# Decoder layer: attention, FP8-style context mixing, shared and routed expert feed-forward

A Trainium2 kernel in Tile, and a series of changes to it. Each change is traced through the code, then its result is given.

The kernel walks the attention steps of each batch in Python and fills the gaps with generators held in `jobs`, which emit projections, layer norms, quantised products and routing. `Fill` picks a job by its due step, its `after` keys and a clock counted in `HALF`, and a generator that yields a negative number or a tuple goes back to the list until its wait is over. TensorE accumulates into PSUM tags `sp`, `av` and `mm`, ScalarE and VectorE evacuate them, GpSimd scales and scatters rows, and weights and rows arrive by DMA. The order in which the generators emit code fixes the order in which tiles of one tag take slots, and tracked dependencies order each read after its write. A tail loop mixes the shared expert with the last jobs, and the routed experts and the gathers follow.

## The inputs

The reference program's inputs, by name, type and shape:

~~~text
x: float32 [4, 512, 512]
ctx_2048: float32 [4, 512, 512]
L0_attn_wq: float32 [512, 2048]
L0_attn_wk: float32 [512, 512]
L0_attn_wv: float32 [512, 512]
L0_attn_wo: float32 [2048, 512]
L0_ffn_Wg: float32 [512, 8]
L0_ffn_W1: float32 [8, 512, 704]
L0_ffn_W3: float32 [8, 512, 704]
L0_ffn_W2: float32 [8, 704, 512]
L0_ffn_sw1: float32 [512, 704]
L0_ffn_sw3: float32 [512, 704]
L0_ffn_sw2: float32 [704, 512]
~~~

## The kernel

This version passes the check below. Parts that the changes do not touch are left out, as marked.

~~~python
from contextlib import ExitStack
import concourse.bass as bass
import concourse.tile as tile
from concourse import bass_isa, mybir
from concourse._compat import with_exitstack
from concourse.masks import make_identity
F32 = mybir.dt.float32
I32 = mybir.dt.int32
AF = mybir.ActivationFunctionType
ALU = mybir.AluOpType
AX = mybir.AxisListType
P = 128
LN_EPS = 1e-5
FP8_MAX = 448.0
ACT_EPS = 1e-4
W_EPS = 1e-6
BIG = 1e30
@with_exitstack
def decoder_layer(
    ctx: ExitStack,
    tc: tile.TileContext,
    x: bass.AP,
# ... lines 23 to 36 left out
):
    nc = tc.nc
    B, T, D = x.shape
    HD = 64
    NQ = wq.shape[1] // HD
    E, _, H = W1.shape
    NT = B * T // P
    TB = T // P
    KC = D // P
    NG = NQ // 8
    CAP = B * T // E
    CT = CAP // P
    HCH = [(s, min(P, H - s)) for s in range(0, H, P)]
    NHC = len(HCH)
    WSLOT = 2 * KC * H + NHC * D
# ... lines 52 to 54 left out
    HH = HD // 2
    SPB = 10 * NG
    const = ctx.enter_context(tc.tile_pool(name="const", bufs=1))
    dram = ctx.enter_context(
        tc.tile_pool(name="dram", bufs=1, space=bass.MemoryType.DRAM)
    )
    psum = ctx.enter_context(
        tc.tile_pool(name="psum", bufs=1, space=bass.MemoryType.PSUM)
    )
    ctx.enter_context(tc.manual_schedule())
    def space(name, side):
        c = ExitStack()
        return c, c.enter_context(tc.tile_pool(name=name, bufs=1, side=side))
# ... lines 68 to 72 left out
    xd = dram.tile([E * CAP + B * T, D], F32, name="xd")
    oe = dram.tile([E * CAP, D], F32, name="oe")
    x2 = dram.tile([B * T, D], F32, name="x2")
    h3d = dram.tile([B, P, KC, T], F32, name="h3d")
    rrd = dram.tile([B * NG, 32, P], F32, name="rrd")
    def bank(tag, name, dt=F32):
        bufs = {"sp": 4, "av": 1, "mm": 3}[tag]
        return psum.tile([P, 512], dt, tag=tag, bufs=bufs, name=name)
    accs, wts = {}, {}
    def load_x(b):
        accs[b] = accp.tile([P, TB, D], F32, tag="acc", bufs=2, name=f"acc_{b}")
        nc.sync.dma_start(
            out=accs[b], in_=xf[b * T : (b + 1) * T, :].rearrange("(i p) d -> p i d", p=P)
        )
    def load_q(b, a):
        w = pj.tile([P, KC, 512], F32, tag="wq", bufs=2, name=f"wq_{b}_{a}")
        nc.sync.dma_start(
            out=w, in_=wq[:, a * 512 : (a + 1) * 512].rearrange("(k p) n -> p k n", p=P)
        )
        wts["q", a] = w
    def tile_v(b):
        return pj.tile([P, KC, 512], F32, tag="wq", bufs=2, name=f"wv_{b}")
    def load_v(b):
        w = wts["v0"] if b == 0 else tile_v(b)
        nc.sync.dma_start(out=w, in_=wv.rearrange("(k p) n -> p k n", p=P))
        wts["v"] = w
    def load_k(b, a):
        w = pj.tile([P, KC, P], F32, tag="wk", bufs=2, name=f"wk_{b}_{a}")
        nc.sync.dma_start(
            out=w, in_=wk[:, a * P : (a + 1) * P].rearrange("(k p) n -> p k n", p=P)
        )
        wts["k", a] = w
    def load_o(b, a):
        w = am2.tile([P, 4, D], F32, tag="wo", name=f"wo_{b}_{a}")
        nc.sync.dma_start(
            out=w, in_=wo[a * 512 : (a + 1) * 512, :].rearrange("(r p) n -> p r n", p=P)
        )
        wts["o", a] = w
    rows = {}
    def load_h(b):
        for j in range(TB):
            i = b * TB + j
            rows[b, j] = pj.tile([P, D], F32, tag="h", bufs=4, name=f"h_{b}_{j}")
            nc.sync.dma_start(out=rows[b, j], in_=xf[i * P : (i + 1) * P, :])
    load_h(0)
    ident = const.tile([P, P], F32, name="ident")
    make_identity(nc, ident)
    ident_b = const.tile([P, P], BF16, name="ident_b")
    nc.gpsimd.tensor_copy(ident_b, ident)
    warm = const.tile([P, 1], F32, name="warm")
    nc.scalar.activation(warm, ident[:, 0:1], AF.Exp)
    def spin(n, name):
        pt = bank("sp", f"spin_{name}")
        for j in range(n):
            nc.tensor.transpose(pt[:, 0:P], ident, ident)
    spin(40, "a")
    mask = const.tile([P, T], F32, name="mask")
    nc.gpsimd.memset(mask, 0.0)
    nc.gpsimd.affine_select(
        out=mask[:, T - P : T],
        in_=mask[:, T - P : T],
# ... lines 134 to 138 left out
    )
    rp = am1.tile([P, TB, 4, HD], F32, tag="pT", bufs=2, name="rp")
    nc.sync.dma_start(out=rp, in_=rope.rearrange("(i p) c d -> p i c d", p=P))
    wts["v0"] = tile_v(0)
    load_k(0, 0)
    load_q(0, 0)
    load_v(0)
    ones = const.tile([P, P], F32, name="ones")
    nc.gpsimd.memset(ones, 1.0)
    tri = const.tile([P, P], F32, name="tri")
    nc.gpsimd.affine_select(
        out=tri,
        in_=ones,
# ... lines 152 to 157 left out
    ie_i = const.tile([P, E], I32, name="ie_i")
    nc.gpsimd.iota(ie_i, pattern=[[1, E]], base=-E, channel_multiplier=0)
    ie = const.tile([P, E], F32, name="ie")
    nc.gpsimd.tensor_copy(ie, ie_i)
    spill_i = const.tile([P, NT], I32, name="spill_i")
    nc.gpsimd.iota(spill_i, pattern=[[P, NT]], base=E * CAP, channel_multiplier=1)
    spill = const.tile([P, NT], F32, name="spill")
    nc.gpsimd.tensor_copy(spill, spill_i)
    gk = const.tile([P, NT], F32, name="gk")
    gidx = const.tile([P, NT], I32, name="gidx")
    counts = [const.tile([P, E], F32, name=f"count_{b}") for b in range(B)]
    nc.gpsimd.memset(counts[0], 0.0)
    wg_sb = const.tile([P, KC, E], F32, name="wg_sb")
    nc.sync.dma_start(out=wg_sb, in_=Wg.rearrange("(k p) e -> p k e", p=P))
    def ln_mean_var(row, mv, name):
        st = const.tile([P, 6], F32, tag="st", bufs=4, name=f"st_{name}")
        nc.vector.bn_stats(out=st, in_=row)
        nc.vector.bn_aggr(out=mv, in_=st)
    def ln_tile(tag, b):
        return const.tile([P, TB, 2], F32, tag=f"mv{tag}", name=f"mv{tag}_{b}")
    def ln_root(mv, tag, name):
        n = mv.shape[1]
        def t(key):
            return const.tile([P, n], F32, tag=f"{key}{tag}", bufs=2, name=f"{key}{tag}_{name}")
# ... lines 182 to 187 left out
        for _ in range(4):
            nc.vector.tensor_tensor(r0, ve, rs, ALU.mult)
            nc.vector.tensor_tensor(r0, r0, rs, ALU.mult)
            nc.vector.scalar_tensor_tensor(rs, r0, 1.5, rs, ALU.add, ALU.mult)
        return rs
    def ln_apply(dst, row, mv, rs):
        nc.vector.tensor_scalar(dst, row, mv[:, 0:1], rs, ALU.subtract, ALU.mult)
    def transpose4(src, name):
        pt = bank("mm", name, src.dtype)
        for c in range(4):
            nc.tensor.transpose(
                pt[:, c * P : (c + 1) * P],
                src[:, c * P : (c + 1) * P],
                ident if src.dtype == F32 else ident_b,
            )
        return pt.rearrange("p (c t) -> p c t", c=4)
    hTs, kTs, vs, qTs, aTs, rss, mvs = {}, {}, {}, {}, {}, {}, {}
    over = {}
    def job_hs(b):
        mv = ln_tile("a", b)
        for j in range(TB):
            if b:
                yield "dve", 0, 0.9
            ln_mean_var(rows[b, j], mv[:, j, :], f"a{b}_{j}")
        if b:
            yield "dve", 0, 2.0
        rs = ln_root(mv, "a", b)
        for j in range(TB):
            if b:
                yield "dve", 0, 0.6
            ln_apply(rows[b, j], rows[b, j], mv[:, j, :], rs[:, j : j + 1])
    def job_h(b):
        hT = pj.tile([P, KC, T], F32, tag="hT", name=f"hT_{b}")
        hTs[b] = hT
        for j in range(TB):
            nc.scalar.copy(
                hT[:, :, j * P : (j + 1) * P], transpose4(rows.pop((b, j)), f"ptr_h_{b}_{j}")
            )
            yield 440
    def rotated(b, w, c0, name):
# ... lines 228 to 237 left out
        t2 = pj.tile([P, T], F32, tag="t2", bufs=2, name=f"t2{name}")
        nc.vector.tensor_tensor(t2, ps, rt[:, 1, :], ALU.mult)
        t1 = am1.tile([P, T], F32, tag="qT", bufs=6, name=f"t1{name}")
        nc.vector.tensor_tensor(t1, ps, rt[:, 0, :], ALU.mult)
        ts = pj.tile([P, T], F32, tag="ts", bufs=2, name=f"ts{name}")
# ... lines 243 to 249 left out
    def job_k(b, a):
        t1 = yield from rotated(b, wts["k", a], 0, f"k_{b}_{a}")
        for g in range(2):
            kT = am1.tile([P, T], F32, tag="kT", bufs=4, name=f"kT_{b}_{2 * a + g}")
            for half in range(2):
                nc.sync.dma_start(
                    out=kT[half * HD : (half + 1) * HD, :], in_=t1[g * HD : (g + 1) * HD, :]
                )
            kTs[b, 2 * a + g] = kT
    def job_q(b, p):
        a, r = divmod(p, 4)
        qTs[b, p] = yield from rotated(b, wts["q", a], r * P, f"q_{b}_{p}")
    def job_v(b, j):
        if j == 0:
            vs[b] = am1.tile([P, TB, D], F32, tag="v", bufs=2, name=f"v_{b}")
        ps = bank("mm", f"psv_{b}_{j}")
        for k in range(KC):
            nc.tensor.matmul(
                ps,
                hTs[b][:, k, j * P : (j + 1) * P],
                wts["v"][:, k, :],
                start=(k == 0),
                stop=(k == KC - 1),
            )
            yield 860
        nc.scalar.copy(vs[b][:, j, :], ps)
    rrbs = {}
    def job_r(b, a):
        rr = am2.tile([P, 32], F32, tag="rr", bufs=2, name=f"rr_{b}_{a}")
        nc.vector.reciprocal(rr, rss[b, a])
        yield -0.6
        pt = bank("mm", f"prr_{b}_{a}")
        nc.tensor.transpose(pt[0:32, 0:P], rr, ident)
        rrT = am2.tile([32, P], F32, tag="rrT", bufs=2, name=f"rrT_{b}_{a}")
        nc.scalar.copy(rrT, pt[0:32, 0:P])
        yield 110
        n = b * NG + a
        nc.sync.dma_start(out=rrd[n], in_=rrT)
        rrb = am2.tile([P, 4, T], F32, tag="rrb", name=f"rrb_{b}_{a}")
        rrbs[b, a] = rrb
        rows = rrd[n].rearrange("(r g i) q -> g r (i q)", r=4, g=2)
        for g in range(2):
            nc.sync.dma_start(
                out=rrb[g * HD : (g + 1) * HD, :, :], in_=rows[g].partition_broadcast(HD)
            )
    def over_sums(b, a, r):
        aT = aTs[b, a][:, r, :]
        nc.gpsimd.tensor_tensor(aT, aT, rrbs[b, a][:, r, :], ALU.mult)
    def job_m(b, a):
        for r in range(3):
            over_sums(b, a, r)
        yield 0
    def job_o(b, a):
        aT = aTs[b, a]
        over_sums(b, a, 3)
        over["rrb", b, a] = work.at
        yield -0.6
        for j in range(TB):
            py = bank("mm", f"py_{b}_{a}_{j}")
            for r in range(4):
                nc.tensor.matmul(
                    py,
                    aT[:, r, j * P : (j + 1) * P],
                    wts["o", a][:, r, :],
                    start=(r == 0),
                    stop=(r == 3),
                )
                yield 860
            nc.vector.tensor_tensor(accs[b][:, j, :], py, accs[b][:, j, :], ALU.add)
    def job_zero():
        zero = pj.tile([P, D], F32, tag="h", bufs=4, name="zero")
        nc.gpsimd.memset(zero, 0.0)
        xz = xd[0 : E * CAP, :].rearrange("(n p) d -> n p d", p=P)
        for n in range(E * CAP // P):
            nc.sync.dma_start(out=xz[n], in_=zero)
        yield 0
    def load(f, *args):
        f(*args)
        yield 0
    def quantize_scale(src, inv, name):
        s3d = src.rearrange("p (k c) -> p k c", k=KC)
        v = bp.tile([P, KC, P], F32, tag="qv", bufs=2, name=f"qv_{name}")
        nc.gpsimd.tensor_tensor(v, s3d, inv.unsqueeze(2).to_broadcast([P, KC, P]), ALU.mult)
        return v
    def quantize_round(v, name):
        m = bp.tile([P, KC, P], F32, tag="qm", name=f"qm_{name}")
        nc.vector.tensor_single_scalar(
            m.bitcast(I32), v.bitcast(I32), 0x7F800000, ALU.bitwise_and
        )
        nc.vector.tensor_scalar(m, m, 2.0**-6, 1.5 * 2.0**20, ALU.max, ALU.mult)
        nc.vector.tensor_tensor(v, v, m, ALU.add)
        q = bp.tile([P, D], BF16, tag="qq", bufs=3, name=f"qq_{name}")
        nc.vector.tensor_tensor(q.rearrange("p (k c) -> p k c", k=KC), v, m, ALU.subtract)
        return q
    def block_max(am, src):
        nc.vector.tensor_reduce(
            am,
            src.rearrange("p (k c) -> p k c", k=KC),
            AX.X,
            ALU.max,
            apply_absolute_value=True,
        )
    def block_scales(amax, eps, n, name, tag):
        safe = const.tile([P, n], F32, tag=f"sf{tag}", bufs=2, name=f"sf_{name}")
        nc.vector.tensor_scalar_max(safe, amax, eps)
        inv = const.tile([P, n], F32, tag=f"iv{tag}", bufs=2, name=f"iv_{name}")
        nc.vector.reciprocal(inv, safe)
        nc.vector.tensor_scalar_mul(inv, inv, FP8_MAX)
        nc.vector.tensor_scalar_mul(safe, safe, 1.0 / FP8_MAX)
        return inv, safe
    cTs = {}
    def pace(b):
        return 1 if b < B - 1 else 0.5
    cscales = {}
    def job_cs(b):
        cw = bp.tile([P, TB, D], F32, tag="h3", name=f"cw_{b}")
        nc.sync.dma_start(out=cw, in_=ctx_w[b].rearrange("(i p) d -> p i d", p=P))
        yield -2
        am = const.tile([P, TB, KC], F32, tag="cam", name=f"cam_{b}")
        for nt in range(TB):
            yield "dve", 0, 0.7
            block_max(am[:, nt, :], cw[:, nt, :])
        yield -1
        n = TB * KC
        pt = bank("mm", f"pam_{b}")
        nc.tensor.transpose(pt[0:n, 0:P], am.rearrange("p i k -> p (i k)"), ident)
        mx = const.tile([n, 1], F32, tag="cmx", name=f"cmx_{b}")
        nc.vector.tensor_reduce(mx, pt[0:n, 0:P], AX.X, ALU.max)
        dg = const.tile([n, n], F32, tag="cdg", name=f"cdg_{b}")
        nc.vector.tensor_scalar_mul(dg, ident[0:n, 0:n], mx)
        yield 110
        yield -1
        pr = bank("mm", f"par_{b}")
        nc.tensor.matmul(pr[:, 0:n], ones[0:n, :], dg, start=True, stop=True)
        cscales[b] = block_scales(pr[:, 0:n], W_EPS, n, f"c{b}", "c")
        yield 110
    def job_c(b):
        cws = {}
        def load_c(nt):
            if nt < TB:
                cws[nt] = bp.tile([P, D], F32, tag="h2", bufs=2, name=f"cw_{b}_{nt}")
                nc.sync.dma_start(out=cws[nt], in_=ctx_w[b, nt * P : (nt + 1) * P, :])
        load_c(0)
        load_c(1)
        yield -1.2
        inv, sc = cscales[b]
        cT = bp.tile([P, KC, T], BF16, tag="cT", name=f"cT_{b}")
        cTs[b] = cT, sc
        def turn(nt):
            nc.scalar.copy(
                cT[:, :, nt * P : (nt + 1) * P], transpose4(qs[nt], f"ptr_c_{b}_{nt}")
            )
        qs, vs = [], []
        def scaled(nt):
            ks = slice(nt * KC, (nt + 1) * KC)
            vs.append(quantize_scale(cws.pop(nt), inv[:, ks], f"c{b}_{nt}"))
            load_c(nt + 2)
        scaled(0)
        for nt in range(TB + 1):
            if nt < TB:
                yield "dve", 0.6, 2.4
                qs.append(quantize_round(vs[nt], f"c{b}_{nt}"))
                if nt < TB - 1:
                    scaled(nt + 1)
            else:
                yield -0.8
            if nt:
                turn(nt - 1)
                yield 220
    def job_s(b):
        acc = accs[b]
        mv = ln_tile("b", b)
        for j in range(TB):
            yield "dve", 0, 0.9
            ln_mean_var(acc[:, j, :], mv[:, j, :], f"b{b}_{j}")
        yield "dve", 0, 2.0
        mvs[b] = mv, ln_root(mv, "b", b)
        yield 0
    def job_t(b, j):
        acc = accs[b]
        mv, rs = mvs[b]
        yield "dve", 0, 1.3
        h = bp.tile([P, D], F32, tag="h2", bufs=2, name=f"h2_{b}_{j}")
        ln_apply(h, acc[:, j, :], mv[:, j, :], rs[:, j : j + 1])
        am = const.tile([P, KC], F32, tag="am", bufs=2, name=f"am_{b}_{j}")
        block_max(am, h)
        yield "dve", 0, 1.4
        inv, sx = block_scales(am, ACT_EPS, KC, f"x{b}_{j}", "x")
        cT, sw = cTs[b]
        sc = const.tile([P, TB, KC], F32, tag="sxw", bufs=2, name=f"sxw_{b}_{j}")
        nc.vector.tensor_tensor(
            sc,
            sw.rearrange("p (n k) -> p n k", n=TB),
            sx.unsqueeze(1).to_broadcast([P, TB, KC]),
            ALU.mult,
        )
        v = quantize_scale(h, inv, f"x{b}_{j}")
        yield "dve", 1 * pace(b), 2.4
        q = quantize_round(v, f"x{b}_{j}")
        yield -1 * pace(b)
        hT = bp.tile([P, KC, P], BF16, tag="h2T", bufs=2, name=f"h2T_{b}_{j}")
        nc.scalar.copy(hT, transpose4(q, f"ptr_h2_{b}_{j}"))
        yield 220
        for k in range(KC):
            yield "dve", (0 if k else pace(b)), 1.4
            py = bank("mm", f"py2_{b}_{j}_{k}")
            nc.tensor.matmul(py, hT[:, k, :], cT[:, k, :], start=True, stop=True)
            for n in range(TB):
                at = acc[:, j, n * P : (n + 1) * P]
                nc.vector.scalar_tensor_tensor(
                    at, py[:, n * P : (n + 1) * P], sc[:, n, k : k + 1], at, ALU.mult, ALU.add
                )
            yield 220
    def job_w(b):
# ... lines 464 to 473 left out
        h3 = bp.tile([P, TB, D], F32, tag="h3", name=f"h3_{b}")
# ... lines 475 to 479 left out
        def small(tag, n=E, dt=F32):
            return const.tile([P, TB, n], dt, tag=f"r_{tag}", name=f"r_{tag}_{b}")
        h3Ts = []
        def turn(j):
            h3Ts.append(bp.tile([P, KC, P], F32, tag="h3T", bufs=2, name=f"h3T_{b}_{j}"))
            nc.scalar.copy(h3Ts[j], transpose4(h3[:, j, :], f"ptr_h3_{b}_{j}"))
            nc.sync.dma_start(out=h3d[b, :, :, j * P : (j + 1) * P], in_=h3Ts[j])
# ... lines 487 to 489 left out
        for j in range(TB):
            if j < TB - 1:
                turn(j + 1)
                yield 440
            yield -0.8 * pace(b)
            plg = bank("mm", f"plg_{b}_{j}")[:, 0:E]
            for k in range(KC):
                nc.tensor.matmul(
                    plg, h3Ts[j][:, k, :], wg_sb[:, k, :], start=(k == 0), stop=(k == KC - 1)
                )
            nc.vector.tensor_copy(lg[:, j, :], plg)
            yield 900
        over["h3d", b] = work.at
        yield "dve", 0.8 * pace(b), 2.2
        mx = small("mx", 1)
        nc.vector.tensor_reduce(mx, lg, AX.X, ALU.max)
        ieb = ie.unsqueeze(1).to_broadcast([P, TB, E])
        oh = small("oh")
        nc.vector.tensor_tensor(oh, lg, mx.to_broadcast([P, TB, E]), ALU.is_equal)
        nc.vector.tensor_tensor(oh, oh, ieb, ALU.mult)
        ex = small("ex", 1)
        nc.vector.tensor_reduce(ex, oh, AX.X, ALU.min)
        nc.vector.tensor_tensor(oh, ieb, ex.to_broadcast([P, TB, E]), ALU.is_equal)
        nc.vector.tensor_tensor(lg, lg, mx.to_broadcast([P, TB, E]), ALU.subtract)
        nc.scalar.activation(lg, lg, AF.Exp)
        before = small("before")
        nc.vector.tensor_copy(before[:, 0, :], counts[b])
        for j in range(1, TB):
            nc.vector.tensor_tensor(
                before[:, j, :], before[:, j - 1, :], oh[:, j - 1, :], ALU.add
            )
        if b < B - 1:
            nc.vector.tensor_tensor(
                counts[b + 1], before[:, TB - 1, :], oh[:, TB - 1, :], ALU.add
            )
        yield -0.8 * pace(b)
        pc = bank("mm", f"pc_{b}")[:, 0 : TB * E]
        nc.tensor.matmul(pc, tri, oh.rearrange("p j e -> p (j e)"), start=True, stop=False)
        nc.tensor.matmul(pc, ones, before.rearrange("p j e -> p (j e)"), start=False, stop=True)
        gate = small("gate", 1)
        nc.vector.tensor_reduce(gate, lg, AX.X, ALU.add)
        nc.vector.reciprocal(gate, gate)
        sel = small("sel")
        nc.vector.tensor_tensor(sel, pc.rearrange("p (j e) -> p j e", j=TB), oh, ALU.mult)
        yield 440
        yield "dve", 0.8 * pace(b), 1.6
        cnt = small("cnt", 1)
        nc.vector.tensor_reduce(cnt, sel, AX.X, ALU.add)
        keep = small("keep", 1)
        nc.vector.tensor_single_scalar(keep, cnt, float(CAP), ALU.is_le)
        flat = small("flat", 1)
        nc.vector.tensor_scalar(flat, ex, float(CAP), float(E * CAP - 1), ALU.mult, ALU.add)
        nc.vector.tensor_tensor(flat, flat, cnt, ALU.add)
        bt = slice(b * TB, (b + 1) * TB)
        dst = small("dst", 1)
        sp = spill[:, bt].unsqueeze(2)
        nc.vector.tensor_tensor(dst, flat, sp, ALU.subtract)
        nc.vector.tensor_tensor(dst, dst, keep, ALU.mult)
        nc.vector.tensor_tensor(dst, dst, sp, ALU.add)
        dst_i = small("dst_i", 1, I32)
        nc.vector.tensor_copy(dst_i, dst)
        nc.vector.tensor_tensor(gk[:, bt].unsqueeze(2), gate, keep, ALU.mult)
        last = float(E * CAP - 1)
        nc.vector.tensor_scalar_add(flat, flat, -last)
        nc.vector.tensor_tensor(flat, flat, keep, ALU.mult)
        nc.vector.tensor_scalar_add(gidx[:, bt].unsqueeze(2), flat, last)
        for j in range(TB):
            nc.gpsimd.indirect_dma_start(
                out=xd[:, :],
                out_offset=bass.IndirectOffsetOnAxis(ap=dst_i[:, j, :], axis=0),
                in_=h3[:, j, :],
                in_offset=None,
            )
            if j < TB - 1 and b < B - 1:
                yield -1
    HALF = 7250.0
    class Job:
        def __init__(self, due, cost, key, gen, after, want):
            self.due, self.cost, self.key, self.gen, self.after = due, cost, key, gen, after
            self.heavy, self.ready = 0.0, 0.0
            self.want = (due if want is None else want) - 4 * (key[0] in ("h", "hs", "cs", "c", "s", "t", "w"))
        def rank(self):
            return self.want
    jobs = []
    def add(due, cost, key, gen, *after, want=None):
        jobs.append(Job(due, cost, key, gen, after, want))
    MM4 = 4 * 860
    for b in range(B):
# ... lines 578 to 591 left out
        for a in range(NG):
            za = z + 10 * a
            if za:
# ... lines 595 to 602 left out
                )
                add(za - 20, 0, ("wq", b, a), load(load_q, b, a), (before, 0.5))
                add(
                    za - 10, MM4, ("k", b, a), job_k(b, a),
                    (("h", b), 0.2), (("wk", b, a), 1.5), want=za - 10,
                )
            for r, (due, want) in enumerate(((-9.5, -5.5), (-8.5, -4), (-7, -3), (-5, -1.5))):
                if za or r > 2:
                    add(
                        za + due, MM4, ("q", b, 4 * a + r), job_q(b, 4 * a + r),
                        (("h", b), 0.2), (("wq", b, a), 1.5), want=za + (want if a < NG - 1 else due - 8 * (b == B - 1)),
                    )
            n = b * NG + a
            before = [(("o", *divmod(n - 1, NG)), 0.7)] if n else []
            add(za + 5, 0, ("wo", b, a), load(load_o, b, a), *before)
            before = [(("rrb", *divmod(n - 1, NG)), 0.7)] if n else []
            add(za + 7, 110, ("r", b, a), job_r(b, a), *before)
            add(za + 8, 0, ("m", b, a), job_m(b, a), (("r", b, a), 1.5), want=za + 3)
            add(
                za + 10, 4 * MM4, ("o", b, a), job_o(b, a),
                (("wo", b, a), 1.5), (("x", b), 1), (("m", b, a), 0), want=za + 3,
            )
        before = [(("t", b - 1, j), 0) for j in range(TB)] if b else []
        add(z + 6, 220, ("cs", b), job_cs(b), *([(("w", b - 2), 0.7)] if b > 1 else []))
        add(z + (22 if b else 12), 4 * 220, ("c", b), job_c(b), (("cs", b), 0.2), *before)
        ze = z + SPB + 5
        add(ze, 0, ("s", b), job_s(b), (("o", b, NG - 1), 1))
        for j in range(TB):
            add(
                ze + 2 + j, 8 * 220, ("t", b, j), job_t(b, j),
                (("s", b), 0), (("c", b), 1), *([(("t", b, j - 2), 0)] if j > 1 else []),
            )
        add(ze + 9, 4 * 440 + 4000, ("w", b), job_w(b), *[(("t", b, j), 1) for j in range(TB)], *([(("cs", b + 1), 0)] if b < B - 1 else []))
    add(8, 0, ("zero",), job_zero())
    jobs.sort(key=lambda x: x.rank())
    for key in [("h", 0)]:
        over[key] = -1e9
    class Fill:
        def __init__(self):
            self.now, self.spent, self.at = None, 0.0, 0.0
        def first(self, n, room=0.0, chain=False):
            for i, job in enumerate(jobs):
                if chain and job.key[0] not in ("h", "hs", "cs", "c", "s", "t", "w"):
                    continue
                if (
                    job.due <= n
                    and job.ready <= self.at
                    and (job.heavy > 0) == (room > 0)
                    and job.heavy <= room
                    and all(k in over and over[k] + lag * HALF <= self.at for k, lag in job.after)
                ):
                    return jobs.pop(i)
            return None
        def step(self, job, n):
            got = next(job.gen, None)
            if got is None:
                over[job.key] = self.at
                return None
            if isinstance(got, tuple) or got < 0:
                job.heavy = got[2] if isinstance(got, tuple) else 0.0
                job.ready = self.at + HALF * (got[1] if job.heavy else -got)
                jobs.append(job)
                jobs.sort(key=lambda x: x.rank())
                return None
            self.spent += got
            self.at += got
            return job
        def upto(self, n, pace, room=0.0):
            while room > 0:
                job = self.first(n, room)
                if job is None:
                    break
                room -= job.heavy
                while job:
                    job = self.step(job, n)
            while self.spent < pace:
                job = self.first(n, chain=True)
                while job:
                    job = self.step(job, n)
                if self.now is None:
                    self.now = self.first(n)
                    if self.now is None:
                        return
                self.now = self.step(self.now, n)
        def need(self, n, key):
            while self.now is not None and key not in over:
                self.now = self.step(self.now, n)
            if key in over:
                return
            job = next(job for job in jobs if job.key == key)
            for k, lag in job.after:
                self.need(n, k)
            jobs.remove(job)
            for got in job.gen:
                if not isinstance(got, tuple):
                    self.spent += max(got, 0)
                    self.at += max(got, 0)
            over[key] = self.at
    work = Fill()
    def steps():
        for b in range(B):
            for p in range(0, 4 * NG, 4):
                u, v, w, x = ((b, p + i) for i in range(4))
                yield [[(*u, 0), (*u, 2)], [(*u, 3)]], []
                yield [[(*u, 1), (*v, 1)], [(*v, 0), (*v, 2)]], [u]
                yield [[(*v, 3)], [(*w, 0), (*w, 2)]], [v]
                yield [[(*w, 3)], [(*w, 1), (*x, 1)]], [w]
                yield [[(*x, 0), (*x, 2)], [(*x, 3)]], [x]
    pTs = {}
    def scores(n, banks):
# ... lines 713 to 736 left out
        for c, (scs, at) in enumerate(got):
            pms = []
            for g in range(2):
                pm = am1.tile([P, T], F32, tag="pm", bufs=8, name=f"pm_{n}_{c}_{g}")
                pms.append(pm)
                for b, p, it, o, nk in at:
                    a, r = divmod(p, 4)
                    if (b, a) not in rss:
                        rss[b, a] = am2.tile([P, 32], F32, tag="rs", bufs=2, name=f"rs_{b}_{a}")
                    col = r * 8 + g * 4 + it
                    mn = am1.tile([P, 1], F32, tag="mn", bufs=16, name=f"mn_{n}_{g}_{p}_{it}")
# ... lines 748 to 767 left out
    def turned(n, banks):
        for c, (pms, at) in enumerate(banks):
            for g in range(2):
# ... lines 771 to 775 left out
                for b, p, it, o, nk in at:
                    if (b, p) not in pTs:
                        pTs[b, p] = am1.tile(
# ... lines 779 to 788 left out
    def weighted(n, b, p):
# ... lines 790 to 806 left out
        if r == 0:
            aTs[b, a] = am2.tile([P, 4, T], F32, tag="aT", bufs=2, name=f"aT_{b}_{a}")
# ... lines 809 to 811 left out
    rsrc = am1.tile([P, TB, 2, 2, HD], F32, tag="pT", bufs=2, name="rsrc")
# ... lines 813 to 819 left out
    rt = pj.tile([P, 2, T], F32, name="rt")
# ... lines 821 to 840 left out
    HF = H // P
    HT = H - HF * P
    assert 2 * HT == P
    def load_ffn(slot, w1, w3, w2):
        v13 = slot[:, 0 : 2 * KC * H].rearrange("p (k h) -> p k h", k=KC)
        v2 = slot[:, 2 * KC * H :].rearrange("p (c d) -> p c d", c=NHC)
# ... lines 847 to 862 left out
    def load_h3(b):
        if b < B and b not in h3x and ("h3d", b) in over:
            h3x[b] = se[b % 2].tile([P, KC, T], F32, tag="h3x", name=f"h3x_{b}")
            nc.sync.dma_start(out=h3x[b], in_=h3d[b])
    def job_shared():
        c_pj.close()
        c, pool = space("sep", "right")
        ctx.enter_context(c)
        se[0] = pool
        slot = pool.tile([P, WSLOT], F32, name="slot_s")
        load_h3(0)
        for se["w"] in load_ffn(slot, sw1, sw3, sw2):
            yield -0.7
# ... lines 876 to 906 left out
    slots = [gp.tile([P, WSLOT], F32, name="slot_e0")]
    evw = {}
    def job_e0():
        for evw[0] in load_ffn(slots[0], W1[0], W3[0], W2[0]):
            yield -1
# ... lines 912 to 914 left out
    def xtile(i):
        if i not in xts:
            xts[i] = gp.tile([P, D], F32, tag="xt", bufs=6, name=f"xt_{i}")
            nc.sync.dma_start(out=xts[i], in_=x2[i * P : (i + 1) * P, :])
    def up(w13, xT, gT, c, cols, name, mid=None):
        at = (c * P, H + HT + c * P) if c < HF else (HF * P,)
        ps = [bank("sp", f"p{m}_{name}") for m in range(len(at))]
        for pp, o in zip(ps, at):
            for k in range(KC):
# ... lines 924 to 927 left out
                    start=(k == 0),
                    stop=(k == KC - 1),
                )
                if mid and k % 2:
                    mid()
        g = gT[:, c, :]
        if c < HF:
            nc.scalar.activation(g, ps[0][:, 0:cols], AF.Silu)
            nc.vector.tensor_tensor(g, ps[1][:, 0:cols], g, ALU.mult)
            return
        nc.scalar.activation(g[HT:P, :], ps[0][0:HT, 0:cols], AF.Silu)
        gv = g.rearrange("p (a two t) -> p two a t", two=2, t=P)
        pv = ps[0][:, 0:cols].rearrange("p (a two t) -> p two a t", two=2, t=P)
        nc.vector.tensor_tensor(gv[0:HT, 0], pv[HT:P, 0], gv[HT:P, 0], ALU.mult)
        nc.vector.tensor_tensor(gv[HT:P, 1], pv[HT:P, 1], gv[HT:P, 1], ALU.mult)
    def down(gT, w2, t, name, tag, mid=None):
        pys = []
        for i in range(2):
            py = bank(tag, f"{name}_{i}")
            pys.append(py)
            for c in range(HF):
                nc.tensor.matmul(
                    py,
                    gT[:, c, (t + i) * P : (t + i + 1) * P],
                    w2[:, c, :],
                    start=(c == 0),
                    stop=False,
                )
                if mid and c % 2:
                    mid()
        for i, py in enumerate(pys):
            nc.tensor.matmul(
                py,
                gT[i * HT : (i + 1) * HT, HF, (t + i) * P : (t + i + 1) * P],
                w2[i * HT : (i + 1) * HT, HF, :],
                start=False,
                stop=True,
            )
        return pys
    def shared_up(b, c, mid=None):
        if c == 0:
            gTs[b] = gp.tile([P, NHC, T], F32, tag="gT", bufs=2, name=f"gT_{b}")
        up(se["w"][0], h3x[b], gTs[b], c, T, f"s{b}_{c}", mid)
        if c == NHC - 1:
            se["next"] = b + 2
            load_h3(b + 2)
    routed = set()
    def rows_ahead(units):
        for f, *args in units[:1]:
            if f is shared_down:
                for i in range(2):
                    xtile(args[0] * TB + args[1] + i)
    def shared_down(b, j, mid=None):
        for i in range(b * TB + j, b * TB + j + 2):
            xtile(i)
        for k, py in enumerate(down(gTs[b], se["w"][1], j, f"ys_{b}_{j}", "sp", mid)):
            i = b * TB + j + k
            nc.vector.tensor_tensor(xts[i], py, xts[i], ALU.add)
            if i in routed:
                nc.sync.dma_start(out=outf[i * P : (i + 1) * P, :], in_=xts[i])
            else:
                nc.sync.dma_start(out=x2[i * P : (i + 1) * P, :], in_=xts[i])
                routed_later.append(i)
    routed_later = []
    units = []
    for b in range(B):
        units += [(shared_up, b, c) for c in range(1 if b else 0, NHC)]
        if b < B - 1:
            units.append((shared_up, b + 1, 0))
        units += [(shared_down, b, j) for j in range(0, TB, 2)]
    def between():
        work.at += 1720
        work.upto(n, 1e18, 2.5)
    while jobs or work.now:
        n += 1
        f, *args = units.pop(0)
        rows_ahead(units)
        f(*args, between)
        if se["next"] >= B - 1:
            load_h3(B - 1)
    c_am2.close()
    c_bp.close()
    c_acc.close()
    c_e, ep = space("ep", "left")
    ctx.enter_context(c_e)
    slots.append(ep.tile([P, WSLOT], F32, name="slot_e1"))
    def load_e(e):
        if e < E:
            for evw[e] in load_ffn(slots[e % 2], W1[e], W3[e], W2[e]):
                pass
    xes, xTs, egTs = {}, {}, {}
    def load_rows(e):
        if e < E:
            for t in range(CT):
                xe = ep.tile([P, D], F32, tag="xe", bufs=4, name=f"xe_{e}_{t}")
                r0 = e * CAP + t * P
                nc.sync.dma_start(out=xe, in_=xd[r0 : r0 + P, :])
                xes[e, t] = xe
    def turn_rows(e):
        if e < E:
            xTs[e] = ep.tile([P, KC, CAP], F32, tag="xT", bufs=2, name=f"xT_{e}")
            for t in range(CT):
                nc.scalar.copy(
                    xTs[e][:, :, t * P : (t + 1) * P],
                    transpose4(xes[e, t], f"ptr_e_{e}_{t}"),
                )
    def expert_up(e, c):
        if e < E:
            if c == 0:
                egTs[e] = ep.tile([P, NHC, CAP], F32, tag="egT", bufs=2, name=f"egT_{e}")
            up(evw[e][0], xTs[e], egTs[e], c, CAP, f"e{e}_{c}")
# ... lines 1039 to 1044 left out
    turn_rows(0)
    f, *args = units.pop(0)
    f(*args)
    expert_up(0, 0)
    for e in range(E):
# ... lines 1050 to 1052 left out
                turn_rows(e + 1)
                load_rows(e + 2)
        expert_up(e + 1, 0)
        for t, py in enumerate(down(egTs[e], evw[e][1], 0, f"epy_{e}", "mm")):
            yo = ep.tile([P, D], F32, tag="yo", bufs=2, name=f"yo_{e}_{t}")
            nc.vector.tensor_copy(yo, py)
            r0 = e * CAP + t * P
            nc.sync.dma_start(out=oe[r0 : r0 + P, :], in_=yo)
        load_e(e + 2)
    f, *args = units.pop(0)
    f(*args)
    ogs = {}
    def gather(i):
        xtile(i)
        ogs[i] = ep.tile([P, D], F32, tag="og", bufs=5, name=f"og_{i}")
        nc.gpsimd.indirect_dma_start(
            out=ogs[i],
            out_offset=None,
            in_=oe[:, :],
            in_offset=bass.IndirectOffsetOnAxis(ap=gidx[:, i : i + 1], axis=0),
        )
    def combine(i, last):
        nc.vector.scalar_tensor_tensor(
            xts[i], ogs[i], gk[:, i : i + 1], xts[i], ALU.mult, ALU.add
        )
        routed.add(i)
        if last:
            nc.sync.dma_start(out=outf[i * P : (i + 1) * P, :], in_=xts[i])
# ... lines 1081 to 1099 left out
_INS = [
# ... lines 1101 to 1114 left out
def _rope_tables(n_tokens, head_dim):
    import numpy as np
    d = np.arange(0, head_dim, 2, dtype=np.float32)
    freqs = np.float32(10000.0) ** (-d / np.float32(head_dim))
    theta = np.outer(np.arange(n_tokens, dtype=np.float32), freqs).astype(np.float32)
    cos, sin = np.cos(theta), np.sin(theta)
    c = np.concatenate([cos, cos], -1)
    s = np.concatenate([-sin, sin], -1)
    q = np.float32(-1.0 / np.sqrt(head_dim))
    return np.ascontiguousarray(np.stack([c, s, q * c, q * s], 1), dtype=np.float32)
def kernel(**inputs):
# ... lines 1126 to 1134 left out
    for name, a in given.items():
        a = _np.ascontiguousarray(a)
        arrays[f"in_{name}_dram"] = a
        args.append(
            nc.dram_tensor(
# ... lines 1140 to 1143 left out
    args.append(nc.dram_tensor("out_0_dram", shape, F32, kind="ExternalOutput").ap())
# ... lines 1145 to 1149 left out
~~~

## The check

Each version is built for the chip and then run in the instruction-level simulator with its race detector on. The run must end, and the outputs must be finite and agree with the reference within bounds. A version can fail by a data race (a PSUM bank conflict among them), a semaphore race, a deadlock, NaN or inf, wrong values, a read of memory that it has not written, or a refusal by the build. The simulator fills memory that was never written with NaN and refuses most reads of bytes that still belong to an earlier tile. Tile gives a tile its slot at its first write; tiles of one tag take their slots in the order in which the code first writes them, while other ready work may be reordered; a deadlock over slots is found when the kernel is built.

## Change 1, to the kernel above

This one passes the check and is taken as given; a later change starts from it.

~~~diff
--- before.py
+++ after.py
@@ -90,10 +90,8 @@
             out=w, in_=wq[:, a * 512 : (a + 1) * 512].rearrange("(k p) n -> p k n", p=P)
         )
         wts["q", a] = w
-    def tile_v(b):
-        return pj.tile([P, KC, 512], F32, tag="wq", bufs=2, name=f"wv_{b}")
     def load_v(b):
-        w = wts["v0"] if b == 0 else tile_v(b)
+        w = pj.tile([P, KC, 512], F32, tag="wq", bufs=2, name=f"wv_{b}")
         nc.sync.dma_start(out=w, in_=wv.rearrange("(k p) n -> p k n", p=P))
         wts["v"] = w
     def load_k(b, a):
@@ -139,7 +137,6 @@
     )
     rp = am1.tile([P, TB, 4, HD], F32, tag="pT", bufs=2, name="rp")
     nc.sync.dma_start(out=rp, in_=rope.rearrange("(i p) c d -> p i c d", p=P))
-    wts["v0"] = tile_v(0)
     load_k(0, 0)
     load_q(0, 0)
     load_v(0)
@@ -201,7 +198,7 @@
                 ident if src.dtype == F32 else ident_b,
             )
         return pt.rearrange("p (c t) -> p c t", c=4)
-    hTs, kTs, vs, qTs, aTs, rss, mvs = {}, {}, {}, {}, {}, {}, {}
+    hTs, kTs, vs, qTs, aTs, rss, rrbs, mvs = {}, {}, {}, {}, {}, {}, {}, {}
     over = {}
     def job_hs(b):
         mv = ln_tile("a", b)
@@ -560,8 +557,8 @@
                 in_=h3[:, j, :],
                 in_offset=None,
             )
-            if j < TB - 1 and b < B - 1:
-                yield -1
+            if j < TB - 1:
+                yield -1 * pace(b)
     HALF = 7250.0
     class Job:
         def __init__(self, due, cost, key, gen, after, want):
@@ -928,8 +925,9 @@
                     start=(k == 0),
                     stop=(k == KC - 1),
                 )
-                if mid and k % 2:
-                    mid()
+            if mid:
+                mid()
+                mid = None
         g = gT[:, c, :]
         if c < HF:
             nc.scalar.activation(g, ps[0][:, 0:cols], AF.Silu)
@@ -940,10 +938,10 @@
         pv = ps[0][:, 0:cols].rearrange("p (a two t) -> p two a t", two=2, t=P)
         nc.vector.tensor_tensor(gv[0:HT, 0], pv[HT:P, 0], gv[HT:P, 0], ALU.mult)
         nc.vector.tensor_tensor(gv[HT:P, 1], pv[HT:P, 1], gv[HT:P, 1], ALU.mult)
-    def down(gT, w2, t, name, tag, mid=None):
+    def down(gT, w2, t, name, mid=None):
         pys = []
         for i in range(2):
-            py = bank(tag, f"{name}_{i}")
+            py = bank("mm", f"{name}_{i}")
             pys.append(py)
             for c in range(HF):
                 nc.tensor.matmul(
@@ -953,8 +951,8 @@
                     start=(c == 0),
                     stop=False,
                 )
-                if mid and c % 2:
-                    mid()
+            if mid and i == 0:
+                mid()
         for i, py in enumerate(pys):
             nc.tensor.matmul(
                 py,
@@ -980,7 +978,7 @@
     def shared_down(b, j, mid=None):
         for i in range(b * TB + j, b * TB + j + 2):
             xtile(i)
-        for k, py in enumerate(down(gTs[b], se["w"][1], j, f"ys_{b}_{j}", "sp", mid)):
+        for k, py in enumerate(down(gTs[b], se["w"][1], j, f"ys_{b}_{j}", mid)):
             i = b * TB + j + k
             nc.vector.tensor_tensor(xts[i], py, xts[i], ALU.add)
             if i in routed:
@@ -995,16 +993,19 @@
         if b < B - 1:
             units.append((shared_up, b + 1, 0))
         units += [(shared_down, b, j) for j in range(0, TB, 2)]
-    def between():
-        work.at += 1720
-        work.upto(n, 1e18, 2.5)
+    rest = None
     while jobs or work.now:
-        n += 1
         f, *args = units.pop(0)
         rows_ahead(units)
+        def between():
+            work.at += 3440
+            work.upto(n + 0.5, 1e18, 5.0)
         f(*args, between)
+        work.at += 3440
+        work.upto(n + 1, 1e18, 5.0)
         if se["next"] >= B - 1:
             load_h3(B - 1)
+        n += 1
     c_am2.close()
     c_bp.close()
     c_acc.close()
@@ -1053,7 +1054,7 @@
                 turn_rows(e + 1)
                 load_rows(e + 2)
         expert_up(e + 1, 0)
-        for t, py in enumerate(down(egTs[e], evw[e][1], 0, f"epy_{e}", "mm")):
+        for t, py in enumerate(down(egTs[e], evw[e][1], 0, f"epy_{e}")):
             yo = ep.tile([P, D], F32, tag="yo", bufs=2, name=f"yo_{e}_{t}")
             nc.vector.tensor_copy(yo, py)
             r0 = e * CAP + t * P
~~~

## Change 2, on top of change 1

~~~diff
--- before.py
+++ after.py
@@ -90,8 +90,10 @@
             out=w, in_=wq[:, a * 512 : (a + 1) * 512].rearrange("(k p) n -> p k n", p=P)
         )
         wts["q", a] = w
+    def tile_v(b):
+        return pj.tile([P, KC, 512], F32, tag="wq", bufs=2, name=f"wv_{b}")
     def load_v(b):
-        w = pj.tile([P, KC, 512], F32, tag="wq", bufs=2, name=f"wv_{b}")
+        w = wts["v0"] if b == 0 else tile_v(b)
         nc.sync.dma_start(out=w, in_=wv.rearrange("(k p) n -> p k n", p=P))
         wts["v"] = w
     def load_k(b, a):
@@ -137,6 +139,7 @@
     )
     rp = am1.tile([P, TB, 4, HD], F32, tag="pT", bufs=2, name="rp")
     nc.sync.dma_start(out=rp, in_=rope.rearrange("(i p) c d -> p i c d", p=P))
+    wts["v0"] = tile_v(0)
     load_k(0, 0)
     load_q(0, 0)
     load_v(0)
@@ -198,7 +201,7 @@
                 ident if src.dtype == F32 else ident_b,
             )
         return pt.rearrange("p (c t) -> p c t", c=4)
-    hTs, kTs, vs, qTs, aTs, rss, rrbs, mvs = {}, {}, {}, {}, {}, {}, {}, {}
+    hTs, kTs, vs, qTs, aTs, rss, mvs = {}, {}, {}, {}, {}, {}, {}
     over = {}
     def job_hs(b):
         mv = ln_tile("a", b)
@@ -274,7 +277,7 @@
     def job_r(b, a):
         rr = am2.tile([P, 32], F32, tag="rr", bufs=2, name=f"rr_{b}_{a}")
         nc.vector.reciprocal(rr, rss[b, a])
-        yield -0.6
+        yield -0.8
         pt = bank("mm", f"prr_{b}_{a}")
         nc.tensor.transpose(pt[0:32, 0:P], rr, ident)
         rrT = am2.tile([32, P], F32, tag="rrT", bufs=2, name=f"rrT_{b}_{a}")
~~~

The change brings back `tile_v` with an early `tile()` call for batch 0, drops the first of two `rrbs` definitions, and lengthens the wait after the reciprocal in `job_r`. Two things are to be checked: whether the `wq` tiles take their two slots in an order that `load_q` and `load_v` can follow, and whether `job_r` still fills `rrb` before `over_sums` reads it.

The prologue calls `tile_v(0)`, then `load_k(0, 0)`, `load_q(0, 0)` and `load_v(0)`. The early call writes nothing, and a slot is taken at the first write. Tag `wq` therefore sees the DMA into `wq_0_0` first and the DMA into `wv_0` second: two tiles against `bufs=2`, in the same order as in the version it starts from. For later batches `tile_v(b)` runs inside `load_v`, one line ahead of the `dma_start` that writes it, so call order and write order agree.

`rrbs = {}` ahead of `job_r` still binds the name before any generator runs. `job_r` emits both broadcast DMAs into `rrb`, and only its end enters `("r", b, a)` in `over`. `job_m` lists `(("r", b, a), 1.5)` and `job_o` lists `(("m", b, a), 0)`, so all four `over_sums` reads follow both DMAs in code and wait for them.

Of `job_r`'s tiles only `rr` stays live across `yield -0.8`. The next `job_r` needs the `"rrb"` key that `job_o` sets, so one `rr` faces `bufs=2`.

Verdict: it passes the check.

Result: the version passed the check.

## Change 3, on top of change 2

~~~diff
--- before.py
+++ after.py
@@ -277,7 +277,7 @@
     def job_r(b, a):
         rr = am2.tile([P, 32], F32, tag="rr", bufs=2, name=f"rr_{b}_{a}")
         nc.vector.reciprocal(rr, rss[b, a])
-        yield -0.8
+        yield -0.6
         pt = bank("mm", f"prr_{b}_{a}")
         nc.tensor.transpose(pt[0:32, 0:P], rr, ident)
         rrT = am2.tile([32, P], F32, tag="rrT", bufs=2, name=f"rrT_{b}_{a}")
@@ -360,15 +360,24 @@
     cTs = {}
     def pace(b):
         return 1 if b < B - 1 else 0.5
+    def rows_c(b):
+        tiles = {}
+        def load_c(nt):
+            if nt < TB:
+                tiles[nt] = bp.tile([P, D], F32, tag="h2", bufs=2, name=f"cw_{b}_{nt}")
+                nc.sync.dma_start(out=tiles[nt], in_=ctx_w[b, nt * P : (nt + 1) * P, :])
+        return tiles, load_c
     cscales = {}
     def job_cs(b):
-        cw = bp.tile([P, TB, D], F32, tag="h3", name=f"cw_{b}")
-        nc.sync.dma_start(out=cw, in_=ctx_w[b].rearrange("(i p) d -> p i d", p=P))
-        yield -2
+        cws, load_c = rows_c(b)
+        load_c(0)
+        load_c(1)
+        yield -1.5
         am = const.tile([P, TB, KC], F32, tag="cam", name=f"cam_{b}")
         for nt in range(TB):
-            yield "dve", 0, 0.7
-            block_max(am[:, nt, :], cw[:, nt, :])
+            yield "dve", (0.7 if nt else 0), 0.7
+            block_max(am[:, nt, :], cws.pop(nt))
+            load_c(nt + 2)
         yield -1
         n = TB * KC
         pt = bank("mm", f"pam_{b}")
~~~

The change makes `job_cs` load its rows one at a time into the two `h2` slots instead of one `h3` tile, and shortens a wait in `job_r`. Two things are to be checked: whether `job_cs`, `job_c` and `job_t` first write their `h2` tiles in an order that always frees a slot, and whether `block_max` reads each row before `load_c(nt + 2)` refills its slot.

`job_cs` now puts its rows in tag `h2`, `bufs=2`, where `job_t` puts `h`. `load_c(0)` and `load_c(1)` fill both slots, and `load_c(2)` and `load_c(3)` each refill the one just read. Two rows are thus live at every wait until row 2 is reduced, 1.5 + 0.7 + 0.7 = 2.9 half-steps or more.

With batches `SPB` steps apart, `job_cs(1)` is due at `SPB + 6` and `job_t(0, 0)` at `SPB + 7`, and neither names the other in `after`. `job_t(0, 0)` can thus come up in any of these waits. In the 0.7 wait behind `load_c(3)`, it emits `ln_apply(h, ...)` while rows 2 and 3 hold both slots. Row 2 is released by a `block_max` that comes later in code on VectorE. `tc.manual_schedule()`, by its name, leaves that order to the code, and the Trainium skill's PSUM page calls the VectorE queue strict FIFO. `h` waits for `block_max`, and `block_max` waits behind `h`: zero of two slots can come free.

At the second place `block_max` precedes `load_c(nt + 2)` in code, so each refill follows its read; row 2's read is never reached.

Verdict: it deadlocks.

Result: the version deadlocked.

~~~text
DeadlockException: Deadlock detected!
Tile h2_0_0_3032 (needed by I-3033, InstTensorScalarPtr from kernel.py::194) is waiting for a slot of tag 'h2' of pool 'bp' (bufs=2); all of that tag's slots are held by cw_1_2_2977, cw_1_3_3030.
Tile sc_53_1_0_3126 (needed by I-3128, InstMatmult from kernel.py::735) is waiting for a slot of tag 'sp' of pool 'psum' (bufs=4); all of that tag's slots are held by pt_50_0_1_3069, pt_50_1_1_3082, sc_53_0_0_3122, sc_53_0_1_3123.
If the tiles on a line above must be live at the same time, raise bufs= for their tag or give some of them another tag.
  line 1158, in kernel: with _tile.TileContext(nc) as tc:
~~~

## Change 4, on top of change 2

~~~diff
--- before.py
+++ after.py
@@ -277,7 +277,7 @@
     def job_r(b, a):
         rr = am2.tile([P, 32], F32, tag="rr", bufs=2, name=f"rr_{b}_{a}")
         nc.vector.reciprocal(rr, rss[b, a])
-        yield -0.8
+        yield -0.6
         pt = bank("mm", f"prr_{b}_{a}")
         nc.tensor.transpose(pt[0:32, 0:P], rr, ident)
         rrT = am2.tile([32, P], F32, tag="rrT", bufs=2, name=f"rrT_{b}_{a}")
~~~

The change shortens the wait in `job_r` between the reciprocal into `rr` and the transpose of `rr` from 0.8 to 0.6. Two things are to be checked: whether the `mm` bank for `prr` still comes free in the order in which the code then writes that tag, and whether `rrb` is rewritten only after `over_sums` has read the previous group's values.

After `yield -0.6`, `job_r` opens `prr`, transposes `rr` into it and reads it with `nc.scalar.copy(rrT, pt[0:32, 0:P])`, all before `yield 110`. The wait sets `heavy` to 0, and `"r"` is not among the chain keys, so `upto` resumes the job as `self.now`. No other job then stands at a positive yield, where `job_v` and `job_o` leave an accumulator open; the printed jobs close their bank before each waiting yield. Outside the jobs `down` keeps one `mm` bank while it calls `mid`. `prr` is then the second of three banks, and its reader is emitted before another bank is asked for, so a different resume time cannot exhaust the tag.

`rrb` has one slot. Its readers are `over_sums` for parts 0 to 2 in `job_m` and for part 3 in `job_o`, and `job_o` lists `(("m", b, a), 0)`. Only after part 3 does `over["rrb", b, a] = work.at` run. The next `job_r` lists that key, so its two DMAs come after all four reads in code and are held until the reads end.

Verdict: it passes the check.

Result: the version passed the check.

## Change 5, on top of change 2

~~~diff
--- before.py
+++ after.py
@@ -277,7 +277,7 @@
     def job_r(b, a):
         rr = am2.tile([P, 32], F32, tag="rr", bufs=2, name=f"rr_{b}_{a}")
         nc.vector.reciprocal(rr, rss[b, a])
-        yield -0.8
+        yield -0.6
         pt = bank("mm", f"prr_{b}_{a}")
         nc.tensor.transpose(pt[0:32, 0:P], rr, ident)
         rrT = am2.tile([32, P], F32, tag="rrT", bufs=2, name=f"rrT_{b}_{a}")
@@ -499,8 +499,8 @@
                 )
             nc.vector.tensor_copy(lg[:, j, :], plg)
             yield 900
-        over["h3d", b] = work.at
-        yield "dve", 0.8 * pace(b), 2.2
+        over["h3d", b] = 0
+        yield "dve", 0.5 * pace(b), 2.2
         mx = small("mx", 1)
         nc.vector.tensor_reduce(mx, lg, AX.X, ALU.max)
         ieb = ie.unsqueeze(1).to_broadcast([P, TB, E])
@@ -522,7 +522,7 @@
             nc.vector.tensor_tensor(
                 counts[b + 1], before[:, TB - 1, :], oh[:, TB - 1, :], ALU.add
             )
-        yield -0.8 * pace(b)
+        yield -0.5 * pace(b)
         pc = bank("mm", f"pc_{b}")[:, 0 : TB * E]
         nc.tensor.matmul(pc, tri, oh.rearrange("p j e -> p (j e)"), start=True, stop=False)
         nc.tensor.matmul(pc, ones, before.rearrange("p j e -> p (j e)"), start=False, stop=True)
@@ -532,7 +532,7 @@
         sel = small("sel")
         nc.vector.tensor_tensor(sel, pc.rearrange("p (j e) -> p j e", j=TB), oh, ALU.mult)
         yield 440
-        yield "dve", 0.8 * pace(b), 1.6
+        yield "dve", 0.5 * pace(b), 1.6
         cnt = small("cnt", 1)
         nc.vector.tensor_reduce(cnt, sel, AX.X, ALU.add)
         keep = small("keep", 1)
~~~

The change records `over["h3d", b]` as 0 instead of `work.at`, and shortens one wait in `job_r` and three in `job_w`. Two things are to be checked: whether `load_h3` and any job waiting on that key still follow the writes of `h3d`, and whether the earlier stages of `job_w` take their `mm` banks in an order in which each comes free.

`over["h3d", b] = 0` stands below the loop that calls `turn(j + 1)`. Each `turn` ends in the DMA into `h3d`, and `h3Ts[j]` inside `turn(1)` can be indexed only if `turn(0)` has appended its tile. All four stores are therefore emitted before the key exists. Of that key `load_h3` tests only `("h3d", b) in over`, and `first` asks `k in over` before it compares the clock. A value of 0 can end the lag early, but a job that waits on the key still comes after the stores in code. `h3d` is a tracked DRAM tile, so the load waits for the stores.

In `job_w`, `turn` opens a bank that `nc.scalar.copy` reads at once. `plg` opens after a wait and is read by `nc.vector.tensor_copy(lg[:, j, :], plg)` before `yield 900`. `pc` opens after `yield -0.5 * pace(b)` and is read into `sel` before `yield 440`.

`job_w` thus holds one `mm` bank at a time and none at a waiting yield. With one accumulator of `self.now` and one of `down`, that is three of three. In `job_r`, `prr` likewise opens and closes between yields, so the shorter waits move requests without adding a live bank.

Verdict: it passes the check.

Result: the version passed the check.

## Change 6, on top of change 2

~~~diff
--- before.py
+++ after.py
@@ -277,7 +277,7 @@
     def job_r(b, a):
         rr = am2.tile([P, 32], F32, tag="rr", bufs=2, name=f"rr_{b}_{a}")
         nc.vector.reciprocal(rr, rss[b, a])
-        yield -0.8
+        yield -0.6
         pt = bank("mm", f"prr_{b}_{a}")
         nc.tensor.transpose(pt[0:32, 0:P], rr, ident)
         rrT = am2.tile([32, P], F32, tag="rrT", bufs=2, name=f"rrT_{b}_{a}")
@@ -615,15 +615,14 @@
             n = b * NG + a
             before = [(("o", *divmod(n - 1, NG)), 0.7)] if n else []
             add(za + 5, 0, ("wo", b, a), load(load_o, b, a), *before)
-            before = [(("rrb", *divmod(n - 1, NG)), 0.7)] if n else []
-            add(za + 7, 110, ("r", b, a), job_r(b, a), *before)
-            add(za + 8, 0, ("m", b, a), job_m(b, a), (("r", b, a), 1.5), want=za + 3)
+            before = [(("o", *divmod(n - 1, NG)), 0)] if n else []
+            add(za + 7.5, 110, ("r", b, a), job_r(b, a), *before)
             add(
                 za + 10, 4 * MM4, ("o", b, a), job_o(b, a),
-                (("wo", b, a), 1.5), (("x", b), 1), (("m", b, a), 0), want=za + 3,
+                (("wo", b, a), 1.5), (("x", b), 1), (("r", b, a), 1.5),
             )
         before = [(("t", b - 1, j), 0) for j in range(TB)] if b else []
-        add(z + 6, 220, ("cs", b), job_cs(b), *([(("w", b - 2), 0.7)] if b > 1 else []))
+        add(z + (20 if b else 8), 220, ("cs", b), job_cs(b))
         add(z + (22 if b else 12), 4 * 220, ("c", b), job_c(b), (("cs", b), 0.2), *before)
         ze = z + SPB + 5
         add(ze, 0, ("s", b), job_s(b), (("o", b, NG - 1), 1))
@@ -632,7 +631,7 @@
                 ze + 2 + j, 8 * 220, ("t", b, j), job_t(b, j),
                 (("s", b), 0), (("c", b), 1), *([(("t", b, j - 2), 0)] if j > 1 else []),
             )
-        add(ze + 9, 4 * 440 + 4000, ("w", b), job_w(b), *[(("t", b, j), 1) for j in range(TB)], *([(("cs", b + 1), 0)] if b < B - 1 else []))
+        add(ze + 9, 4 * 440 + 4000, ("w", b), job_w(b), *[(("t", b, j), 1) for j in range(TB)])
     add(8, 0, ("zero",), job_zero())
     jobs.sort(key=lambda x: x.rank())
     for key in [("h", 0)]:
~~~

The change removes the `add` of `job_m`, ties `job_o` to `job_r` and `job_r` to the previous `job_o`, moves `job_cs`, drops its link with `job_w`, and shortens a wait. Two things are to be checked: whether all four parts of `aT` are multiplied by `rrb` before the matmuls of `job_o`, and whether `job_cs` and `job_w` take the single `h3` slot in a workable order.

`over_sums(b, a, r)` multiplies one part `aTs[b, a][:, r, :]` by `rrbs[b, a][:, r, :]`, the broadcast reciprocals of `rss[b, a]`. The printed code calls it in two places: `job_m` loops over `range(3)`, and `job_o` calls `over_sums(b, a, 3)`. The diff removes the only printed `add` that creates a `job_m` generator and leaves the body of `job_o` as it was. Parts 0, 1 and 2 are never multiplied.

`job_o` then accumulates `for r in range(4)` with `start=(r == 0)` and adds `py` to `accs[b]`. Three of the four terms, six of a group's eight heads, enter without their division by the row sum. The new entry `(("r", b, a), 1.5)` makes `rrb` ready in time but runs no multiply.

For `h3`, `job_w(b)` is due at `z + SPB + 14` and `job_cs(b + 1)` comes due `SPB + 20` after the same `z`, with no key between them. The slot passes on only after the holder's last reader, so their order cannot alter data. The output carries unnormalised attention in every batch.

Verdict: it gives wrong values.

Result: the version gave wrong values.

~~~text
output 0 (4, 512, 512): relative error 3.607e+00 (under 2e-2 is asked for); farthest at (1, 439, 326): -29.9433536529541 for -1.6275346279144287
~~~
